# A change to a kernel

A Trainium2 kernel in raw Bass for eight cores. Each change is traced through the code before it is run; then its result is given, and at the end why.

## The inputs

From the reference program:

~~~python
kernel_name = 'mk_prb_d1_jaxref_1024_64761f'
def setup_inputs(seed: int = 0):
    np.random.seed(seed)
    _w = jnp.asarray
    def _L0_attn_setup():
        import jax, jax.numpy as jnp
        import numpy as np
        key = jax.random.key(seed)
        ks = jax.random.split(key, 5)
        B, T, D = (4, 4096, 1024)
        x = jax.random.normal(ks[0], (B, T, D), dtype=jnp.float32)
        Wqkv = jax.random.normal(ks[1], (D, 3 * D), dtype=jnp.float32) * D ** (-0.5)
        bqkv = jax.random.normal(ks[2], (3 * D,), dtype=jnp.float32) * 0.02
        Wout = jax.random.normal(ks[3], (D, D), dtype=jnp.float32) * D ** (-0.5)
        bout = jax.random.normal(ks[4], (D,), dtype=jnp.float32) * 0.02
        return {'x': x, 'Wqkv': Wqkv, 'bqkv': bqkv, 'Wout': Wout, 'bout': bout}
    _L0_attn_in = _L0_attn_setup()
    def _L0_ffn_setup():
        import jax, jax.numpy as jnp
        import numpy as np
        D_IN, D_HID = (1024, 4096)
        def _ternary(key, shape):
            return jax.random.randint(key, shape, -1, 2).astype(jnp.float32)
        def _tlin(x, w, s):
            return jnp.einsum('bsi,oi->bso', x, w) * s
        key = jax.random.key(seed)
        ks = jax.random.split(key, 12)
        inv = lambda fan: 1.0 / np.sqrt(fan).astype(np.float32)
        return {'x': jax.random.normal(ks[0], (4, 2048, D_IN), dtype=jnp.float32), 'w1_w': _ternary(ks[1], (D_HID, D_IN)), 'w1_s': jax.random.uniform(ks[2], (D_HID,), dtype=jnp.float32) * inv(D_IN), 'w2_w': _ternary(ks[3], (D_HID, D_IN)), 'w2_s': jax.random.uniform(ks[4], (D_HID,), dtype=jnp.float32) * inv(D_IN), 'h1_w': _ternary(ks[5], (D_HID, D_HID)), 'h1_s': jax.random.uniform(ks[6], (D_HID,), dtype=jnp.float32) * inv(D_HID), 'h2_w': _ternary(ks[7], (D_HID, D_HID)), 'h2_s': jax.random.uniform(ks[8], (D_HID,), dtype=jnp.float32) * inv(D_HID), 'w3_w': _ternary(ks[9], (D_IN, D_HID)), 'w3_s': jax.random.uniform(ks[10], (D_IN,), dtype=jnp.float32) * inv(D_HID)}
    _L0_ffn_in = _L0_ffn_setup()
    _d = {
        "L0_attn_x": _L0_attn_in["x"],
        "L0_attn_Wqkv": _L0_attn_in["Wqkv"],
        "L0_attn_bqkv": _L0_attn_in["bqkv"],
        "L0_attn_Wout": _L0_attn_in["Wout"],
        "L0_attn_bout": _L0_attn_in["bout"],
        "L0_ffn_w1_w": _L0_ffn_in["w1_w"],
        "L0_ffn_w1_s": _L0_ffn_in["w1_s"],
        "L0_ffn_w2_w": _L0_ffn_in["w2_w"],
        "L0_ffn_w2_s": _L0_ffn_in["w2_s"],
        "L0_ffn_h1_w": _L0_ffn_in["h1_w"],
        "L0_ffn_h1_s": _L0_ffn_in["h1_s"],
        "L0_ffn_h2_w": _L0_ffn_in["h2_w"],
        "L0_ffn_h2_s": _L0_ffn_in["h2_s"],
        "L0_ffn_w3_w": _L0_ffn_in["w3_w"],
        "L0_ffn_w3_s": _L0_ffn_in["w3_s"],
    }
    _x0 = _d["L0_attn_x"]
    _d["L0_attn_x"] = jax.random.normal(jax.random.fold_in(jax.random.key(seed), 1), (4, 4096, 1024), dtype=_x0.dtype)
    del _x0
    return _d
~~~

## The kernel

This version passes the check below. Parts that the changes do not touch are left out, as marked.

~~~python
import numpy as np
import ml_dtypes
import concourse.bass as bass
import concourse.mybir as mybir
from concourse.bass_utils import run_bass_kernel_spmd
from contextlib import ExitStack
F32 = mybir.dt.float32
BF16 = mybir.dt.bfloat16
F16 = mybir.dt.float16
AF = mybir.ActivationFunctionType
ALU = mybir.AluOpType
B, T, D, H = 4, 4096, 1024, 4096
NCORES = 8
TT = 1024
DC = D // 128
HC = H // 128
EPS = 1e-5
f32 = np.float32
TILES = [2, 3, 0, 1]
PIECES = [(0, 0, 512), (0, 512, 512), (1, 0, 1024), (2, 0, 1024), (3, 0, 1024)]
QP = (3, 4)
NORMS = [("k", 0), ("k", 1), ("k", 2), ("k", 3), ("q", 3), ("k", 4), ("q", 4)]
LAYER_GROUPS = [16, 16, 4]
LAYER_BASE = [0, 16, 32]
NG = 36
OPERAND = [
# ... lines 27 to 30 left out
RESULT = [{11: 7, 12: 8, 21: 9, 22: 10}, {11: 2, 12: 5, 21: 4, 22: 6}]
WO_FROM = 8
NR = 9
class Ring:
    def __init__(self):
        self.items = []
        self.at = {}
    def add(self, key):
        self.at[key] = len(self.items)
        self.items.append(key)
# ... lines 41 to 43 left out
        for kind in ("k", "q", "v"):
# ... lines 45 to 57 left out
def psum_order():
    place, before, last = {}, {}, {}
    def use(key, *banks):
        place[key] = banks
        before[key] = []
        for b in banks:
            if last.get(b) is not None and last[b] not in before[key]:
                before[key].append(last[b])
            last[b] = key
    def pair(n):
        return 2 * n, 2 * n + 1
    def stats(p):
        half = (p,) if p < 2 else (0, 1)
        use(("sum", p, 0), *[2 + h for h in half])
        use(("ssq", p, 0), *[4 + h for h in half])
    stats(0)
    for p, (_, lo, n) in enumerate(PIECES):
        half = (p,) if p < 2 else (0, 1)
        for oc in range(DC):
            if p < 2:
                use(("k", p, oc), (6, 7, 0, 1)[oc % 4])
            else:
                use(("k", p, oc), *pair((3, 0)[oc % 2]))
            if p < 4 and oc == (3 if p == 0 else 1):
                stats(p + 1)
        use(("kn", p, 0), *[4 + h for h in half])
        for oc in range(DC):
            if p in QP:
                use(("q", p, oc), *pair((3, 0, 1)[oc % 3]))
        if p in QP:
            use(("qn", p, 0), 2, 3)
        for oc in range(DC):
            if p < 2:
                use(("v", p, oc), (6, 7, 0, 1)[oc % 4])
            else:
                use(("v", p, oc), *pair((3, 0, 2 if p in QP else 1)[oc % 3]))
    for t in range(2):
        for n in range(HC):
            use(("w1", t, n), *pair((1, 2, 3, 0)[(2 * n) % 4]))
            use(("w2", t, n), *pair((1, 2, 3, 0)[(2 * n + 1) % 4]))
            if t == 0 and n % 2 and n // 2 >= WO_FROM:
                m = n - 1 - 2 * WO_FROM
                use(("wo", 0, m), *pair((1, 2, 3, 0)[m % 4]))
                use(("wo", 0, m + 1), *pair((1, 2, 3, 0)[(m + 1) % 4]))
        use(("st", t, 0), 0, 1)
        use(("st", t, 1), 2, 3)
    return place, before
def build_program():
    nc = bass.Bass("TRN2", target_bir_lowering=False, dynamic_dma_scratch_size=4096)
    x_hbm = nc.dram_tensor("x_fm", [D, T], F32, kind="ExternalInput").ap()
    wqkv = nc.dram_tensor("wqkv_t", [12, 128, 2048], F32, kind="ExternalInput").ap()
    wout = nc.dram_tensor("wout_t", [4, 128, 2048], F32, kind="ExternalInput").ap()
    w1 = nc.dram_tensor("w1_t", [16, 128, 2048], F32, kind="ExternalInput").ap()
    w2 = nc.dram_tensor("w2_t", [16, 128, 2048], F32, kind="ExternalInput").ap()
    h1 = nc.dram_tensor("h1_t", [64, 128, 2048], F32, kind="ExternalInput").ap()
    h2 = nc.dram_tensor("h2_t", [64, 128, 2048], F32, kind="ExternalInput").ap()
    w3 = nc.dram_tensor("w3_t", [16, 128, 2048], F32, kind="ExternalInput").ap()
    consts = nc.dram_tensor("consts", [128, 168], F32, kind="ExternalInput").ap()
    ones_h = nc.dram_tensor("ones_bf", [128, 128], BF16, kind="ExternalInput").ap()
    out_h = nc.dram_tensor("out_fm", [D, T // 2], F32, kind="ExternalOutput").ap()
    part_h = nc.dram_tensor("part_fm", [D, T // 2], F32).ap()
    xn1_h = nc.dram_tensor("xn1", [128, DC * TT], F16).ap()
    RING = ring_order()
    PLACE, BEFORE = psum_order()
    with ExitStack() as ctx:
        en = ctx.enter_context
        cst = en(nc.sbuf_tensor("cst", [128, 168], F32))
        ones_sb = en(nc.sbuf_tensor("ones_sb", [128, 128], BF16))
        kv_acc = en(nc.sbuf_tensor("kv_acc", [128, 8], F32))
        kvp = en(nc.sbuf_tensor("kvp", [128, 8], F32))
        blk = en(nc.sbuf_tensor("blk", [128, 11 * 8192], F16))
        ring = en(nc.sbuf_tensor("ring", [128, NR * 2048], F16))
        ta = en(nc.sbuf_tensor("ta", [128, 512], F32))
        tb = en(nc.sbuf_tensor("tb", [128, 512], F32))
        tu = en(nc.sbuf_tensor("tu", [128, 512], F32))
        ps = en(nc.psum_tensor("ps", [128, 4096], F32))
        BK, BV, BO, S1C, S2C, H1C, H2C, S3C = 8, 16, 24, 32, 64, 96, 128, 160
        def block(b, lo=0, n=8192):
            return blk[:, b * 8192 + lo:b * 8192 + lo + n]
        def chunk(b, c, n=1):
            return block(b, c * 512, n * 512)
        def f32_at(b, lo, n):
            return block(b, lo // 2, 2 * n).bitcast(F32)
        xs = [blk[:, j * 2048:(j + 1) * 2048].bitcast(F32) for j in range(10)]
        xb = [block(2, 4096 + j * 1024, 1024).bitcast(BF16) for j in range(2)]
# ... lines 143 to 155 left out
        xn_buf = [block(9), block(10)]
# ... lines 157 to 160 left out
        quads = blk[:, :].rearrange("p (b c t) -> p b c t", b=11, c=16)
        def rows(buf, c, n=TT):
            return buf[:, c * n:(c + 1) * n]
        def slot(pos, n=2048):
            return ring[:, (pos % NR) * 2048:(pos % NR) * 2048 + n]
        def area(key):
            banks = PLACE[key]
            return ps[:, banks[0] * 512:(banks[-1] + 1) * 512]
        def halves(key):
            return [ps[:, b * 512:(b + 1) * 512] for b in PLACE[key]]
        def seg(ap, p):
            _, lo, n = PIECES[p]
            return ap[:, lo:lo + n]
        def steps(ap, p):
            _, lo, n = PIECES[p]
            return [ap[:, c:c + 512] for c in range(lo, lo + n, 512)]
        def bank(k, G):
            n = {1: 0, 2: 0, 6: 1, 7: 1, 4: 1}.get(k, 2 + G % 2)
            return ps[:, n * 512:(n + 1) * 512]
        def sem(name):
            return en(nc.semaphore(name))
        s_ini, s_one = sem("s_ini"), sem("s_one")
        s_x = [sem(f"s_x{j}") for j in range(14)]
        s_w = [sem(f"s_w{j}") for j in range(NR)]
        s_xo = [sem(f"s_xo{j}") for j in range(4)]
        s_po = [sem(f"s_po{j}") for j in range(4)]
        s_save = sem("s_save")
        s_load = sem("s_load")
        s_pt = [sem(f"s_pt{j}") for j in range(8)]
        s_ot = [sem(f"s_ot{j}") for j in range(8)]
        s_sum, s_ssq, s_nrm, s_wo = sem("s_sum"), sem("s_ssq"), sem("s_nrm"), sem("s_wo")
        s_mm = {kind: sem("s_mm_" + kind) for kind in ("k", "q", "v", "w1", "w2")}
        s_P = {k: sem(f"s_P{k}") for k in range(1, 8)}
        s_take = {kind: sem("s_take_" + kind) for kind in ("k", "q", "v")}
        s_sqx, s_sqk = sem("s_sqx"), sem("s_sqk")
        s_u2, s_ln, s_rstd = sem("s_u2"), sem("s_ln"), sem("s_rstd")
        s_kln, s_rk, s_qln, s_rq = sem("s_kln"), sem("s_rk"), sem("s_qln"), sem("s_rq")
        s_sil, s_a = sem("s_sil"), sem("s_a")
        s_g = {q: sem(f"s_g{q}") for q in (11, 12, 21, 22)}
        s_set, s_xb, s_mean, s_var, s_ub = sem("s_set"), sem("s_xb"), sem("s_mean"), sem("s_var"), sem("s_ub")
        s_sqp, s_kp = sem("s_sqp"), sem("s_kp")
        s_na, s_xn, s_tp, s_tm, s_kv = sem("s_na"), sem("s_xn"), sem("s_tp"), sem("s_tm"), sem("s_kv")
        s_qs, s_qk, s_A, s_add = sem("s_qs"), sem("s_qk"), sem("s_A"), sem("s_add")
        s_S = {n: sem(f"s_S{n}") for n in range(1, 5)}
        s_T = {n: sem(f"s_T{n}") for n in range(1, 5)}
        s_b, s_u3, s_c22, s_c21, s_c12 = sem("s_b"), sem("s_u3"), sem("s_c22"), sem("s_c21"), sem("s_c12")
        s_y = {q: sem(f"s_y{q}") for q in (11, 12, 21, 22)}
        X_FILL = {}
        count = [0] * 10
        for p in range(5):
            for c in range(DC):
                if p < 2:
                    X_FILL[(p, c)] = (c - c % 2 if p else 10 + c // 2), 16
                    count[c] = 16 * (c % 2 == 0)
                else:
# ... lines 216 to 218 left out
        def x_slot(p, c):
            return xs[(PIECES[p][0] * DC + c) % 10]
        def x_landed(eng, p, c):
            j, value = X_FILL[(p, c)]
            eng.wait_ge(s_x[j], value)
            return seg(x_slot(p, c), p)
        def group_of(t, layer, j):
            return t * NG + LAYER_BASE[layer] + j
        def where(G):
            t, g = divmod(G, NG)
            layer = 0 if g < 16 else 1 if g < 32 else 2
            return t, layer, g - LAYER_BASE[layer]
        def result_count(G):
            t, layer, j = where(G)
            return t * 32 + LAYER_BASE[layer] + j + 1
        def y_count(G):
            t, layer, j = where(G)
            return t * 4 + j + 1
        def t_count(t, layer, q):
            return t * 12 + layer * 4 + q + 1
# ... lines 239 to 272 left out
        for pos, (kind, _, _) in enumerate(RING.items):
# ... lines 274 to 276 left out
        def landed(eng, key):
            pos = RING.at[key]
            eng.wait_ge(s_w[pos % NR], fills[pos])
            return slot(pos)
        def weight_source(kind, i, n):
            if kind in ("k", "q", "v"):
                return wqkv[{"q": 0, "k": 4, "v": 8}[kind] + n, :, :]
            if kind in ("w1", "w2", "wo"):
                return {"w1": w1, "w2": w2, "wo": wout}[kind][n, :, :]
            quarter = ("A11", "A21", "A22", "A12").index(kind)
            layer, j = where(n)[1:]
            return (h1, h2, w3)[layer][j * 4 + quarter, :, :]
        def pool_program(po):
            for pos, (kind, i, n) in enumerate(RING.items):
                if kind == "S1":
                    continue
                if pos == 0:
                    po.wait_ge(s_x[11], 16)
                if pos == 2:
                    po.wait_ge(s_x[4], 16)
                if pos >= NR:
                    po.wait_ge(*ring_done(pos - NR))
                    if RING.items[pos - NR][0] == "S1":
                        po.wait_ge(s_S[2], ring_done(pos - NR)[1])
                po.dma_start(out=slot(pos), in_=weight_source(kind, i, n)).then_inc(s_w[pos % NR], 16)
        def out_rows(j, q):
            return j + (4 if q in (21, 22) else 0)
        Y = [(t, j, q) for t in range(2) for j in range(4) for q in (11, 22, 21, 12)]
        Y_AT = {key: n for n, key in enumerate(Y)}
        def y_place(t, j, q):
            r, col = out_rows(j, q), t * TT + (512 if q in (12, 22) else 0)
            return slice(r * 128, (r + 1) * 128), slice(col, col + 512)
        def sp_program(sp):
            sp.dma_start(out=ones_sb[:, :], in_=ones_h).then_inc(s_one, 16)
            for p in range(2):
                if p == 1:
                    sp.dma_start(out=cst[:, :], in_=consts).then_inc(s_ini, 16)
                    sp.wait_ge(s_x[12], 16)
                t0 = TILES[0] * TT + p * 512
                for c in range(0, DC, 2):
                    sp.dma_start(out=blk[:, c * 2048:(c + 2) * 2048].bitcast(F32).rearrange("p (c t) -> p c t", c=2)
                                 [:, :, p * 512:(p + 1) * 512],
                                 in_=x_hbm[c * 128:(c + 2) * 128, t0:t0 + 512].rearrange("(c p) t -> p c t", c=2)
                                 ).then_inc(s_x[X_FILL[(p, c)][0]], 16)
            for p in range(2, 5):
                i = PIECES[p][0]
                for c in range(DC):
                    n = i * DC + c
                    if n >= 10:
                        sp.wait_ge(s_xn, n - 9 + DC)
                    sp.dma_start(out=xs[n % 10], in_=x_hbm[c * 128:(c + 1) * 128, TILES[i] * TT:(TILES[i] + 1) * TT]
                                 ).then_inc(s_x[n % 10], 16)
            sp.wait_ge(s_xn, 5 * DC)
            sp.dma_start(out=xn1_h, in_=xn_buf[1]).then_inc(s_save, 16)
            sp.wait_ge(s_save, 16)
            sp.wait_ge(s_mm["v"], 5 * DC)
            def load_x(n):
                t, c = divmod(n, DC)
                if n >= 4:
                    sp.wait_ge(s_po[n % 4], 16 * (n // 4))
                sp.dma_start(out=xo[n % 4], in_=x_hbm[c * 128:(c + 1) * 128, t * TT:(t + 1) * TT]
                             ).then_inc(s_xo[n % 4], 16)
            for n in range(3):
                load_x(n)
            for n in range(2 * DC):
                t, c = divmod(n, DC)
                sp.wait_ge(s_add, n + 1)
                sp.dma_start(out=part_h[c * 128:(c + 1) * 128, t * TT:(t + 1) * TT], in_=xo[n % 4]
                             ).then_inc(s_po[n % 4], 16)
                if n + 3 < 2 * DC:
                    load_x(n + 3)
            for j in range(4):
                sp.wait_ge(s_po[j], 64)
            def load_part(n):
                t, j, q = Y[n]
                r, col = y_place(t, j, q)
                sp.dma_start(out=pt[n % 8], in_=part_h[r, col]).then_inc(s_pt[n % 8], 16)
            for t in range(2):
                sp.wait_ge(s_P[7], group_of(t, 1, 15) + 1)
                if t == 0:
                    sp.wait_ge(s_P[2], group_of(0, 1, 15) + 1)
                    sp.dma_start(out=xn_buf[0], in_=xn1_h).then_inc(s_load, 16)
                for n in range(16 * t, 16 * t + 8):
                    load_part(n)
                for n in range(16 * t, 16 * t + 16):
                    _, j, q = Y[n]
                    r, col = y_place(t, j, q)
                    sp.wait_ge(s_y[q], t * 4 + j + 1)
                    sp.dma_start(out=out_h[r, col], in_=ot[n % 8]).then_inc(s_ot[n % 8], 16)
                    if n + 8 < 16 * t + 16:
                        load_part(n + 8)
            for j in range(8):
                sp.wait_ge(s_ot[j], 64)
        def pe_program(pe):
            def room(key):
                for old in BEFORE[key]:
                    if old[0] == "st":
                        products_taken(old)
                    else:
                        pe.wait_ge(*taken(old))
            def products_taken(key):
                last = group_of(key[1], 2, 3)
                if key[2] == 0:
                    pe.wait_ge(s_y[11], y_count(last))
                    pe.wait_ge(s_c21, last + 1)
                else:
                    pe.wait_ge(s_c12, last + 1)
            def stat_pair(p, j):
                J = p * 4 + j
                if j == 0:
                    room(("sum", p, 0))
                    room(("ssq", p, 0))
                pe.wait_ge(s_xb, J + 1)
                for out, src in zip(halves(("sum", p, 0)), steps(xb[J % 2], p)):
                    m = pe.matmul(out, ones_sb[:, :], src, start=(j == 0), stop=(j == 3))
                m.then_inc(s_sum, 1)
                pe.wait_ge(s_sqp, J + 1)
                for out, src in zip(halves(("ssq", p, 0)), steps(sq[J % 2], p)):
                    m = pe.matmul(out, ones_sb[:, :], src, start=(j == 0), stop=(j == 3))
                m.then_inc(s_ssq, 1)
            def norm_pair(kind, p, j):
                key = (kind + "n", p, 0)
                if j == 0:
                    room(key)
                J = NORMS.index((kind, p)) * 4 + j
                pe.wait_ge(s_kp, J + 1)
                for out, src in zip(halves(key), steps(kp[j], p)):
                    m = pe.matmul(out, ones_sb[:, :], src, start=(j == 0), stop=(j == 3))
                m.then_inc(s_nrm, 1)
            def out_tile(kind, p, oc):
                i = PIECES[p][0]
                w = landed(pe, (kind, i, oc // 2))
                room((kind, p, oc))
                for kc in range(DC):
                    if oc == 0 and kind == "k":
                        pe.wait_ge(s_xn, p * DC + kc + 1)
                    lo = kc * 256 + oc % 2 * 128
                    for out, src in zip(halves((kind, p, oc)), steps(rows(xn_buf[i % 2], kc), p)):
                        m = pe.matmul(out, w[:, lo:lo + 128], src, start=(kc == 0), stop=(kc == DC - 1))
                m.then_inc(s_mm[kind], 1)
            def first_tiles():
                for oc in range(4):
                    room(("k", 0, oc))
                w = [landed(pe, ("k", 0, oc // 2)) for oc in range(4)]
                for kc in range(DC):
                    if kc in (3, 5, 7):
                        stat_pair(1, kc // 2 - 1)
                    pe.wait_ge(s_xn, kc + 1)
                    for oc in range(4):
                        lo = kc * 256 + oc % 2 * 128
                        m = pe.matmul(halves(("k", 0, oc))[0], w[oc][:, lo:lo + 128],
                                      steps(rows(xn_buf[0], kc), 0)[0], start=(kc == 0), stop=(kc == DC - 1))
                        if kc == DC - 1:
                            m.then_inc(s_mm["k"], 1)
            def hidden1(t):
                xn = xn_buf[0]
                if t == 1:
                    pe.wait_ge(s_load, 16)
                for u in range(16):
                    a = landed(pe, ("w1", t, u))
                    b = landed(pe, ("w2", t, u))
                    for jo in range(2):
                        n = 2 * u + jo
                        for kind, w in (("w1", a), ("w2", b)):
                            p = halves((kind, t, n))
                            room((kind, t, n))
                            for kc in range(DC):
                                for h in range(2):
                                    m = pe.matmul(p[h], w[:, kc * 256 + jo * 128:kc * 256 + (jo + 1) * 128],
                                                  rows(xn, kc)[:, h * 512:(h + 1) * 512],
                                                  start=(kc == 0), stop=(kc == DC - 1))
                            m.then_inc(s_mm[kind], 1)
                    if t == 0 and u >= WO_FROM:
                        attention_out(*divmod(u - WO_FROM, 4))
            def attention_out(s, u):
                w = landed(pe, ("wo", s, u))
                for jo in range(2):
# ... lines 454 to 456 left out
                    for kc in range(DC):
                        if u == 0 and jo == 0:
                            pe.wait_ge(s_qk, s * DC + kc + 1)
                        for h in range(2):
                            m = pe.matmul(p[h], w[:, kc * 256 + jo * 128:kc * 256 + (jo + 1) * 128],
# ... lines 462 to 464 left out
            def product(k, G, w, first):
                t, layer, j = where(G)
                for kc in range(16):
                    if j == 0 and k in (1, 2, 3):
                        quad = {1: 11, 2: 21, 3: 22}[k]
                        if layer > 0:
                            pe.wait_ge(s_g[quad], t * 32 + LAYER_BASE[layer - 1] + kc + 1)
                        else:
                            pe.wait_ge(s_A, t * HC + 2 * kc + (1 if k == 1 else 2))
                    if j == 0 and k >= 4 and kc % 4 == 0:
                        pe.wait_ge(s_T[{4: 4, 5: 1, 6: 2, 7: 3}[k]], t_count(t, layer, kc // 4))
                    m = pe.matmul(bank(k, G), w[:, kc * 128:(kc + 1) * 128], chunk(OPERAND[layer][k], kc),
                                  start=(first and kc == 0), stop=(kc == 15),
                                  skip_group_check=not first)
                m.then_inc(s_P[k], 1)
            def finish(G):
                t, _, g = G // NG, 0, G % NG
                pe.wait_ge(s_u3, G + 1)
                product(4, G, slot(RING.at[("A22", t, g)]), False)
                pe.wait_ge(s_c22, G + 1)
                pe.wait_ge(s_S[4], G + 1)
                product(3, G, slot(RING.at[("A12", t, g)]), False)
# ... lines 487 to 510 left out
                product(2, G, landed(pe, ("A12", t, g)), False)
                pe.wait_ge(s_b, G + 1)
                pe.wait_ge(s_S[3], G + 1)
                product(7, G, slot(RING.at[("A21", t, g)]), False)
                if g == NG - 1:
                    finish(G)
            pe.wait_ge(s_one, 16)
            for j in range(4):
                stat_pair(0, j)
            first_tiles()
            stat_pair(1, 3)
            for oc in range(4, DC):
                out_tile("k", 0, oc)
            for oc in range(DC):
                out_tile("v", 0, oc)
                if oc >= 4:
                    norm_pair("k", 0, oc - 4)
            for p in range(1, 5):
                for oc in range(DC):
                    out_tile("k", p, oc)
                    if p < 4 and oc % 2:
                        stat_pair(p + 1, oc // 2)
                normed = "k"
                if p in QP:
                    for oc in range(DC):
                        out_tile("q", p, oc)
                        if oc < 4:
                            norm_pair("k", p, oc)
                    normed = "q"
                for oc in range(DC):
                    out_tile("v", p, oc)
                    if oc < 4:
                        norm_pair(normed, p, oc)
            for t in range(2):
                hidden1(t)
                for g in range(NG):
                    group(t * NG + g)
        def act_program(ac):
            def square_x(p, c):
                J = p * 4 + c // 2
                src = x_landed(ac, p, c)
                if c % 2 == 0 and J >= 2:
                    ac.wait_ge(s_ssq, J - 1)
                out = sq_odd[J % 2] if c % 2 else sq[J % 2]
                ac.activation(seg(out, p), src, AF.Square).then_inc(s_sqx, 1)
            def rstd(p):
                mean, r, u = seg(tmp_f, p), seg(rstd_b, p), seg(u_b, p)
                ac.wait_ge(s_mean, p + 1)
                ac.activation(u, mean, AF.Square).then_inc(s_u2, 1)
                ac.wait_ge(s_var, p + 1)
                ac.activation(r, r, AF.Ln, bias=f32(EPS)).then_inc(s_ln, 1)
                ac.wait_ge(s_ln, p + 1)
                ac.activation(r, r, AF.Exp, scale=f32(-0.5)).then_inc(s_rstd, 1)
            def take(kind, p, oc):
                i = PIECES[p][0]
                dst, bias0, value = {"k": (kbuf, BK, p * DC + oc + 1), "v": (vbuf, BV, p * DC + oc + 1),
                                     "q": (qbuf[i - 2], 0, (p - 3) * DC + oc + 1)}[kind]
                dst = seg(rows(dst, oc), p)
                if kind != "q" and i > 0:
                    ac.wait_ge(s_tp, (i - 1) * DC + oc + 1)
                ac.wait_ge(s_mm[kind], value)
                ac.activation(dst, area((kind, p, oc)), AF.Identity,
                              bias=cst[:, bias0 + oc:bias0 + oc + 1]).then_inc(s_take[kind], 1)
                if kind == "v":
                    return
                n, j = NORMS.index((kind, p)), oc // 2
                if oc % 2 == 0 and n > 0:
                    ac.wait_ge(s_nrm, n * 4 + j - 3)
                if oc % 2 and n * 4 + j > 0:
                    ac.wait_ge(s_kp, n * 4 + j)
                ac.wait_ge(s_take[kind], value)
                ac.activation(seg(kp_odd if oc % 2 else kp[j], p), dst, AF.Square).then_inc(s_sqk, 1)
            def inverse_norm(kind, p):
                dst, s_mid, s_out, value = {"k": (rstdn_b, s_kln, s_rk, p + 1),
                                            "q": (rq_b, s_qln, s_rq, p - 2)}[kind]
                dst = seg(dst, p)
                if kind == "k" and p > 1:
                    ac.wait_ge(s_kv, PIECES[p][0] * DC)
                if kind == "q" and p > 3:
                    ac.wait_ge(s_qs, DC)
                ac.wait_ge(s_nrm, NORMS.index((kind, p)) * 4 + 4)
                ac.activation(dst, area((kind + "n", p, 0)), AF.Ln).then_inc(s_mid, 1)
                ac.wait_ge(s_mid, value)
                ac.activation(dst, dst, AF.Exp, scale=f32(-0.5)).then_inc(s_out, 1)
            def gate(t):
                if t == 1:
                    ac.wait_ge(s_y[21], 4)
                    ac.wait_ge(s_y[12], 4)
                for n in range(HC):
                    v = t * HC + n
                    ac.wait_ge(s_mm["w1"], v + 1)
                    if n > 1:
                        ac.wait_ge(s_A, v - 1)
                    ac.activation(sil[n % 2], area(("w1", t, n)), AF.Silu,
                                  scale=cst[:, S1C + n:S1C + n + 1]).then_inc(s_sil, 1)
# ... lines 606 to 617 left out
            def rest(G):
                results(G, 22, tu[:, :], (s_c22, G + 1))
                results(G, 21, ta[:, :], (s_c21, G + 1))
            def group(G):
# ... lines 622 to 626 left out
                if g > 0:
                    if where(G - 1)[1] < 2:
                        ac.wait_ge(s_g[21], result_count(G - 1))
                    else:
                        ac.wait_ge(s_y[21], y_count(G - 1))
                else:
                    ac.wait_ge(s_A, (t + 1) * HC)
                ac.activation(ta[:, :], bank(1, G), AF.Identity).then_inc(s_a, 1)
                if g > 0:
                    results(G - 1, 12, tb[:, :], (s_c12, G))
                results(G, 11, bank(1, G), (s_P[2], G + 1))
            for c in range(DC):
                square_x(0, c)
            rstd(0)
            for c in range(DC):
                square_x(1, c)
            ac.wait_ge(s_ini, 16)
            for oc in range(DC):
                if oc == 3:
                    rstd(1)
                take("k", 0, oc)
            for oc in range(DC):
                take("v", 0, oc)
            inverse_norm("k", 0)
            for p in range(1, 5):
                for oc in range(DC):
                    take("k", p, oc)
                    if p < 4:
                        square_x(p + 1, oc)
                if p < 4:
                    rstd(p + 1)
                normed = "k"
                if p in QP:
                    for oc in range(DC):
                        take("q", p, oc)
                        if oc == 4:
                            inverse_norm("k", p)
                    normed = "q"
                for oc in range(DC):
                    take("v", p, oc)
                    if oc == 4:
                        inverse_norm(normed, p)
            for t in range(2):
                gate(t)
                for g in range(NG):
                    group(t * NG + g)
        def dve_program(ve):
            def stat_pair(p, j):
                J = p * 4 + j
                a = x_landed(ve, p, 2 * j)
                b = x_landed(ve, p, 2 * j + 1)
                if J >= 2:
                    ve.wait_ge(s_sum, J - 1)
                ve.tensor_tensor(seg(xb[J % 2], p), a, b, ALU.add).then_inc(s_xb, 1)
                ve.wait_ge(s_sqx, p * DC + 2 * j + 2)
                ve.tensor_tensor(seg(sq[J % 2], p), seg(sq[J % 2], p), seg(sq_odd[J % 2], p),
                                 ALU.add).then_inc(s_sqp, 1)
            def norm_pair(kind, p, j):
                n = NORMS.index((kind, p))
                ve.wait_ge(s_sqk, n * DC + 2 * j + 2)
                ve.tensor_tensor(seg(kp[j], p), seg(kp[j], p), seg(kp_odd, p), ALU.add).then_inc(s_kp, 1)
            def rstd(p):
                mean, r, u = seg(tmp_f, p), seg(rstd_b, p), seg(u_b, p)
                ve.wait_ge(s_sum, p * 4 + 4)
                if p:
                    ve.wait_ge(s_xn, p * DC)
                ve.tensor_scalar(mean, area(("sum", p, 0)), float(1.0 / D), None, ALU.mult).then_inc(s_mean, 1)
                ve.wait_ge(s_ssq, p * 4 + 4)
                ve.wait_ge(s_u2, p + 1)
                ve.scalar_tensor_tensor(r, area(("ssq", p, 0)), float(1.0 / D), u,
                                        ALU.mult, ALU.subtract).then_inc(s_var, 1)
                ve.wait_ge(s_rstd, p + 1)
                ve.tensor_mul(u, mean, r).then_inc(s_ub, 1)
                ve.wait_ge(s_ub, p + 1)
                if p >= 3:
                    ve.wait_ge(s_mm["v"], (p - 1) * DC)
            def normalise(p, c):
                k = p * DC + c
                a = seg(x_slot(p, c), p)
                ve.tensor_mul(a, a, seg(rstd_b, p)).then_inc(s_na, 1)
                ve.wait_ge(s_na, k + 1)
                ve.tensor_tensor(seg(rows(xn_buf[PIECES[p][0] % 2], c), p), a, seg(u_b, p),
                                 ALU.subtract).then_inc(s_xn, 1)
            def key_value(i, oc):
                j = i * DC + oc
                if oc == 0:
                    ve.wait_ge(s_rk, i + 2)
                ve.wait_ge(s_take["k"], j + 1 + DC)
                ve.wait_ge(s_take["v"], j + 1 + DC)
                if j:
                    ve.wait_ge(s_tm, j)
                ve.tensor_mul(prod, rows(kbuf, oc), rows(vbuf, oc)).then_inc(s_tp, 1)
                ve.wait_ge(s_tp, j + 1)
                ve.scalar_tensor_tensor(prod, prod, 1.0, rstdn_b, ALU.mult, ALU.mult,
                                        accum_out=kvp[:, oc:oc + 1]).then_inc(s_tm, 1)
                ve.wait_ge(s_tm, j + 1)
                ve.tensor_add(kv_acc[:, oc:oc + 1], kv_acc[:, oc:oc + 1], kvp[:, oc:oc + 1]).then_inc(s_kv, 1)
            def scale_by_norm(s):
                ve.wait_ge(s_rq, s + 1)
                for oc in range(DC):
                    ve.tensor_mul(rows(qbuf[s], oc), rows(qbuf[s], oc), rq_b).then_inc(s_qs, 1)
            def scale_by_kv():
                ve.wait_ge(s_kv, 4 * DC)
                ve.wait_ge(s_qs, 2 * DC)
                for s in range(2):
                    for oc in range(DC):
                        ve.tensor_scalar(rows(qbuf[s], oc), rows(qbuf[s], oc), kv_acc[:, oc:oc + 1], None,
                                         ALU.mult).then_inc(s_qk, 1)
            def t_sum(n, t, layer, q):
                o = OPERAND[layer]
                count = t_count(t, layer, q)
                if n == 1:
# ... lines 739 to 750 left out
            def gate(t):
                for n in range(HC):
                    v = t * HC + n
                    j, upper = divmod(n, 2)
                    ve.wait_ge(s_mm["w2"], v + 1)
                    ve.wait_ge(s_sil, v + 1)
                    o = OPERAND[0]
                    two = (o[2], o[3]) if upper else (o[1], o[5])
                    ve.scalar_tensor_tensor(quads[:, two[0]:two[1] + 1:two[1] - two[0], j, :],
                                            area(("w2", t, n)).rearrange("p (h t) -> p h t", h=2),
                                            cst[:, S2C + n:S2C + n + 1],
                                            sil[n % 2].rearrange("p (h t) -> p h t", h=2),
                                            ALU.mult, ALU.mult).then_inc(s_A, 1)
                    if t == 0 and upper and j < 8:
                        key_value(3, j)
                        if j == 7:
                            scale_by_kv()
                    sums = {8: 0, 9: 1, 11: 2, 15: 3} if t == 0 else {3: 0, 7: 1, 11: 2, 15: 3}
                    if upper and j in sums:
                        if t == 1 and j == 3:
                            for m in range(8):
                                ve.wait_ge(s_ot[m], 32)
                        ve.wait_ge(s_A, v + 1)
                        for m in range(1, 5):
                            t_sum(m, t, 0, sums[j])
                    if t == 0 and upper and j >= WO_FROM:
                        attention_out(2 * (j - WO_FROM))
            def attention_out(first):
                for n in range(first, first + 2):
                    ve.wait_ge(s_wo, n + 1)
                    ve.wait_ge(s_xo[n % 4], 16 * (n // 4 + 1))
                    c = n % DC
                    ve.scalar_tensor_tensor(xo[n % 4], area(("wo", 0, n)), cst[:, BO + c:BO + c + 1],
                                            xo[n % 4], ALU.add, ALU.add).then_inc(s_add, 1)
# ... lines 785 to 796 left out
            def rest_22(G):
                ve.wait_ge(s_P[7], G + 1)
                if G % NG > 0:
                    prev = G - 1
                    if where(prev)[1] < 2:
                        ve.wait_ge(s_g[22], result_count(prev))
                    else:
                        ve.wait_ge(s_y[22], y_count(prev))
                ve.tensor_tensor(tu[:, :], bank(7, G), ta[:, :], ALU.add).then_inc(s_u3, 1)
                ve.wait_ge(s_u3, G + 1)
                ve.tensor_tensor(tu[:, :], bank(5, G), tu[:, :], ALU.add).then_inc(s_c22, 1)
                output(G, 22, tu[:, :], (s_c22, G + 1))
            def rest_21_12(G):
                ve.wait_ge(s_P[4], G + 1)
                ve.tensor_tensor(ta[:, :], bank(4, G), ta[:, :], ALU.add).then_inc(s_c21, 1)
                output(G, 21, ta[:, :], (s_c21, G + 1))
                ve.wait_ge(s_P[3], G + 1)
                ve.tensor_tensor(tb[:, :], bank(3, G), tb[:, :], ALU.add).then_inc(s_c12, 1)
                output(G, 12, tb[:, :], (s_c12, G + 1))
            def group(G):
# ... lines 817 to 863 left out
                output(G, 11, bank(1, G), (s_P[2], G + 1))
                if j == 0 and layer > 0:
                    for q in range(2, 4):
                        t_sum(4, t, layer, q)
                if layer < 2 and j % 4 == 0 and j > 0:
                    ve.wait_ge(s_g[11], result_count(G - 1))
                    ve.wait_ge(s_g[12], result_count(G - 1))
                    t_sum(1, t, layer + 1, j // 4 - 1)
                if g == NG - 1:
                    rest_22(G)
                    rest_21_12(G)
            ve.memset(kv_acc[:, :], 0.0).then_inc(s_set, 1)
            ve.wait_ge(s_set, 1)
            for j in range(4):
                stat_pair(0, j)
            rstd(0)
            for c in range(DC):
                normalise(0, c)
                if c % 2:
                    stat_pair(1, c // 2)
            rstd(1)
            for c in range(DC):
                normalise(1, c)
                if c % 2:
                    norm_pair("k", 0, c // 2)
            for p in range(1, 5):
                for oc in range(DC):
                    if p > 1:
                        key_value(p - 2, oc)
                    if oc % 2:
                        if p < 4:
                            stat_pair(p + 1, oc // 2)
                        norm_pair("k", p, oc // 2)
                if p < 4:
                    rstd(p + 1)
                for c in range(DC):
                    if p < 4:
                        normalise(p + 1, c)
                    if p in QP and c % 2:
                        norm_pair("q", p, c // 2)
                if p in QP:
                    scale_by_norm(p - 3)
            ve.wait_ge(s_ini, 16)
# ... lines 907 to 917 left out
def _prep_shared(inp):
    a = {k: np.ascontiguousarray(np.asarray(v, dtype=np.float32)) for k, v in inp.items()}
    def in_out_tile(wT, n_uo):
        arr = wT.reshape(8, 128, n_uo, 256).transpose(2, 1, 0, 3)
        return np.ascontiguousarray(arr.reshape(n_uo, 128, 2048))
    def halves(w):
        return w.reshape(2, 16, 128, -1).transpose(1, 0, 2, 3).reshape(w.shape)
    def quarters(w):
        n = w.shape[0] // 256
        arr = w.reshape(2, n, 128, 2, 16, 128).transpose(1, 0, 3, 5, 4, 2)
        arr = arr.reshape(n, 4, 128, 2048)[:, [0, 2, 3, 1]]
        return np.ascontiguousarray(arr.reshape(n * 4, 128, 2048))
# ... lines 930 to 938 left out
    def by_half(s):
        return s.reshape(2, 16, 128).transpose(1, 0, 2).reshape(32, 128).T
# ... lines 941 to 951 left out
def _prep_x(x, core):
    b, h = core // 2, core % 2
    xt = np.asarray(x[b], dtype=np.float32).T
    own = xt[:, h * 2048:(h + 1) * 2048]
    other = xt[:, (1 - h) * 2048:(2 - h) * 2048]
    return np.ascontiguousarray(np.concatenate([own, other], axis=1))
# ... lines 958 to 974 left out
~~~

## The check

Each version is built for the chip and then run in the instruction-level simulator with its race detector on. The run must end, and the outputs must be finite and agree with the reference within bounds. A version can fail by a data race, a semaphore race, a deadlock, NaN or inf, wrong values, a read of memory that it has not written, or a refusal by the build. The simulator fills memory that was never written with NaN and refuses most reads of bytes that still belong to an earlier tile.

## Change 1, to the kernel above

~~~diff
--- before.py
+++ after.py
@@ -71,26 +71,32 @@
         use(("sum", p, 0), *[2 + h for h in half])
         use(("ssq", p, 0), *[4 + h for h in half])
     stats(0)
-    for p, (_, lo, n) in enumerate(PIECES):
-        half = (p,) if p < 2 else (0, 1)
+    for oc in range(DC):
+        use(("k", 0, oc), (6, 7, 0, 1)[oc % 4])
+        if oc == 3:
+            stats(1)
+    use(("kn", 0, 0), 4)
+    for oc in range(DC):
+        use(("k", 1, oc), (6, 7, 0, 1)[oc % 4])
+        if oc == 4:
+            stats(2)
+    for p in range(2):
         for oc in range(DC):
-            if p < 2:
-                use(("k", p, oc), (6, 7, 0, 1)[oc % 4])
-            else:
-                use(("k", p, oc), *pair((3, 0)[oc % 2]))
-            if p < 4 and oc == (3 if p == 0 else 1):
+            use(("v", p, oc), (6, 7, 0)[oc % 3])
+            if p == 0 and oc == 4:
+                use(("kn", 1, 0), 1)
+    for p in range(2, 5):
+        for oc in range(DC):
+            use(("k", p, oc), *pair((3, 0)[oc % 2]))
+            if p < 4 and oc == 2:
                 stats(p + 1)
-        use(("kn", p, 0), *[4 + h for h in half])
-        for oc in range(DC):
-            if p in QP:
-                use(("q", p, oc), *pair((3, 0, 1)[oc % 3]))
-        if p in QP:
-            use(("qn", p, 0), 2, 3)
-        for oc in range(DC):
-            if p < 2:
-                use(("v", p, oc), (6, 7, 0, 1)[oc % 4])
-            else:
-                use(("v", p, oc), *pair((3, 0, 2 if p in QP else 1)[oc % 3]))
+        for kind in "qv" if p in QP else "v":
+            for oc in range(DC):
+                use((kind, p, oc), *pair((3, 0, 2 if kind == "v" and p in QP else 1)[oc % 3]))
+                if oc == 2 and kind == ("q" if p in QP else "v"):
+                    use(("kn", p, 0), 4, 5)
+                if oc == 2 and kind == "v" and p in QP:
+                    use(("qn", p, 0), 2, 3)
     for t in range(2):
         for n in range(HC):
             use(("w1", t, n), *pair((1, 2, 3, 0)[(2 * n) % 4]))
@@ -124,7 +130,7 @@
         cst = en(nc.sbuf_tensor("cst", [128, 168], F32))
         ones_sb = en(nc.sbuf_tensor("ones_sb", [128, 128], BF16))
         kv_acc = en(nc.sbuf_tensor("kv_acc", [128, 8], F32))
-        kvp = en(nc.sbuf_tensor("kvp", [128, 8], F32))
+        kvp = en(nc.sbuf_tensor("kvp", [128, 32], F32))
         blk = en(nc.sbuf_tensor("blk", [128, 11 * 8192], F16))
         ring = en(nc.sbuf_tensor("ring", [128, NR * 2048], F16))
         ta = en(nc.sbuf_tensor("ta", [128, 512], F32))
@@ -197,7 +203,7 @@
         s_kln, s_rk, s_qln, s_rq = sem("s_kln"), sem("s_rk"), sem("s_qln"), sem("s_rq")
         s_sil, s_a = sem("s_sil"), sem("s_a")
         s_g = {q: sem(f"s_g{q}") for q in (11, 12, 21, 22)}
-        s_set, s_xb, s_mean, s_var, s_ub = sem("s_set"), sem("s_xb"), sem("s_mean"), sem("s_var"), sem("s_ub")
+        s_xb, s_mean, s_var, s_ub = sem("s_xb"), sem("s_mean"), sem("s_var"), sem("s_ub")
         s_sqp, s_kp = sem("s_sqp"), sem("s_kp")
         s_na, s_xn, s_tp, s_tm, s_kv = sem("s_na"), sem("s_xn"), sem("s_tp"), sem("s_tm"), sem("s_kv")
         s_qs, s_qk, s_A, s_add = sem("s_qs"), sem("s_qk"), sem("s_A"), sem("s_add")
@@ -311,7 +317,7 @@
             for p in range(2):
                 if p == 1:
                     sp.dma_start(out=cst[:, :], in_=consts).then_inc(s_ini, 16)
-                    sp.wait_ge(s_x[12], 16)
+                    sp.wait_ge(s_w[1], 16)
                 t0 = TILES[0] * TT + p * 512
                 for c in range(0, DC, 2):
                     sp.dma_start(out=blk[:, c * 2048:(c + 2) * 2048].bitcast(F32).rearrange("p (c t) -> p c t", c=2)
@@ -414,18 +420,18 @@
                     for out, src in zip(halves((kind, p, oc)), steps(rows(xn_buf[i % 2], kc), p)):
                         m = pe.matmul(out, w[:, lo:lo + 128], src, start=(kc == 0), stop=(kc == DC - 1))
                 m.then_inc(s_mm[kind], 1)
-            def first_tiles():
+            def first_tiles(p):
                 for oc in range(4):
-                    room(("k", 0, oc))
+                    room(("k", p, oc))
                 w = [landed(pe, ("k", 0, oc // 2)) for oc in range(4)]
                 for kc in range(DC):
-                    if kc in (3, 5, 7):
-                        stat_pair(1, kc // 2 - 1)
-                    pe.wait_ge(s_xn, kc + 1)
+                    if p == 1 and kc >= 4 and kc % 2 == 0:
+                        norm_pair("k", 0, kc // 2)
+                    pe.wait_ge(s_xn, p * DC + kc + 1)
                     for oc in range(4):
                         lo = kc * 256 + oc % 2 * 128
-                        m = pe.matmul(halves(("k", 0, oc))[0], w[oc][:, lo:lo + 128],
-                                      steps(rows(xn_buf[0], kc), 0)[0], start=(kc == 0), stop=(kc == DC - 1))
+                        m = pe.matmul(halves(("k", p, oc))[0], w[oc][:, lo:lo + 128],
+                                      steps(rows(xn_buf[0], kc), p)[0], start=(kc == 0), stop=(kc == DC - 1))
                         if kc == DC - 1:
                             m.then_inc(s_mm["k"], 1)
             def hidden1(t):
@@ -517,30 +523,49 @@
             pe.wait_ge(s_one, 16)
             for j in range(4):
                 stat_pair(0, j)
-            first_tiles()
+            first_tiles(0)
+            stat_pair(1, 0)
+            out_tile("k", 0, 4)
+            stat_pair(1, 1)
+            stat_pair(1, 2)
+            out_tile("k", 0, 5)
             stat_pair(1, 3)
+            out_tile("k", 0, 6)
+            out_tile("k", 0, 7)
+            norm_pair("k", 0, 0)
+            norm_pair("k", 0, 1)
+            first_tiles(1)
             for oc in range(4, DC):
-                out_tile("k", 0, oc)
-            for oc in range(DC):
-                out_tile("v", 0, oc)
-                if oc >= 4:
-                    norm_pair("k", 0, oc - 4)
-            for p in range(1, 5):
+                out_tile("k", 1, oc)
+                if oc % 2 == 0:
+                    stat_pair(2, oc // 2 - 2)
+            for p in range(2):
+                for oc in range(DC):
+                    out_tile("v", p, oc)
+                    if p == 0 and oc in (1, 3):
+                        stat_pair(2, oc // 2 + 2)
+                    if p == 0 and oc >= 4:
+                        norm_pair("k", 1, oc - 4)
+            for p in range(2, 5):
                 for oc in range(DC):
                     out_tile("k", p, oc)
-                    if p < 4 and oc % 2:
-                        stat_pair(p + 1, oc // 2)
+                    if p < 4 and oc in (2, 4, 6):
+                        stat_pair(p + 1, oc // 2 - 1)
                 normed = "k"
                 if p in QP:
                     for oc in range(DC):
                         out_tile("q", p, oc)
-                        if oc < 4:
-                            norm_pair("k", p, oc)
+                        if p < 4 and oc == 0:
+                            stat_pair(p + 1, 3)
+                        if 2 <= oc < 6:
+                            norm_pair("k", p, oc - 2)
                     normed = "q"
                 for oc in range(DC):
                     out_tile("v", p, oc)
-                    if oc < 4:
-                        norm_pair(normed, p, oc)
+                    if p not in QP and oc == 0:
+                        stat_pair(p + 1, 3)
+                    if 2 <= oc < 6:
+                        norm_pair(normed, p, oc - 2)
             for t in range(2):
                 hidden1(t)
                 for g in range(NG):
@@ -585,7 +610,7 @@
                                             "q": (rq_b, s_qln, s_rq, p - 2)}[kind]
                 dst = seg(dst, p)
                 if kind == "k" and p > 1:
-                    ac.wait_ge(s_kv, PIECES[p][0] * DC)
+                    ac.wait_ge(s_tm, PIECES[p][0] * DC)
                 if kind == "q" and p > 3:
                     ac.wait_ge(s_qs, DC)
                 ac.wait_ge(s_nrm, NORMS.index((kind, p)) * 4 + 4)
@@ -638,33 +663,46 @@
             for c in range(DC):
                 square_x(0, c)
             rstd(0)
-            for c in range(DC):
+            for c in range(4):
                 square_x(1, c)
             ac.wait_ge(s_ini, 16)
             for oc in range(DC):
-                if oc == 3:
+                if oc == 6:
                     rstd(1)
                 take("k", 0, oc)
+                if oc < 2:
+                    square_x(1, 2 * oc + 4)
+                    square_x(1, 2 * oc + 5)
+            inverse_norm("k", 0)
+            for oc in range(DC):
+                square_x(2, oc)
+                take("k", 1, oc)
             for oc in range(DC):
                 take("v", 0, oc)
-            inverse_norm("k", 0)
-            for p in range(1, 5):
+                if oc == 4:
+                    rstd(2)
+            inverse_norm("k", 1)
+            for oc in range(DC):
+                take("v", 1, oc)
+            for p in range(2, 5):
                 for oc in range(DC):
-                    take("k", p, oc)
                     if p < 4:
                         square_x(p + 1, oc)
-                if p < 4:
-                    rstd(p + 1)
+                    take("k", p, oc)
                 normed = "k"
                 if p in QP:
                     for oc in range(DC):
                         take("q", p, oc)
-                        if oc == 4:
+                        if p < 4 and oc == 0:
+                            rstd(p + 1)
+                        if oc == 6:
                             inverse_norm("k", p)
                     normed = "q"
                 for oc in range(DC):
                     take("v", p, oc)
-                    if oc == 4:
+                    if p not in QP and oc == 0:
+                        rstd(p + 1)
+                    if oc == 6:
                         inverse_norm(normed, p)
             for t in range(2):
                 gate(t)
@@ -718,15 +756,17 @@
                 ve.tensor_mul(prod, rows(kbuf, oc), rows(vbuf, oc)).then_inc(s_tp, 1)
                 ve.wait_ge(s_tp, j + 1)
                 ve.scalar_tensor_tensor(prod, prod, 1.0, rstdn_b, ALU.mult, ALU.mult,
-                                        accum_out=kvp[:, oc:oc + 1]).then_inc(s_tm, 1)
-                ve.wait_ge(s_tm, j + 1)
-                ve.tensor_add(kv_acc[:, oc:oc + 1], kv_acc[:, oc:oc + 1], kvp[:, oc:oc + 1]).then_inc(s_kv, 1)
+                                        accum_out=kvp[:, j:j + 1]).then_inc(s_tm, 1)
             def scale_by_norm(s):
                 ve.wait_ge(s_rq, s + 1)
                 for oc in range(DC):
                     ve.tensor_mul(rows(qbuf[s], oc), rows(qbuf[s], oc), rq_b).then_inc(s_qs, 1)
             def scale_by_kv():
-                ve.wait_ge(s_kv, 4 * DC)
+                ve.wait_ge(s_tm, 4 * DC)
+                ve.tensor_add(kvp[:, 0:16], kvp[:, 0:16], kvp[:, 16:32]).then_inc(s_kv, 1)
+                ve.wait_ge(s_kv, 1)
+                ve.tensor_add(kv_acc[:, :], kvp[:, 0:8], kvp[:, 8:16]).then_inc(s_kv, 1)
+                ve.wait_ge(s_kv, 2)
                 ve.wait_ge(s_qs, 2 * DC)
                 for s in range(2):
                     for oc in range(DC):
@@ -872,28 +912,34 @@
                 if g == NG - 1:
                     rest_22(G)
                     rest_21_12(G)
-            ve.memset(kv_acc[:, :], 0.0).then_inc(s_set, 1)
-            ve.wait_ge(s_set, 1)
             for j in range(4):
                 stat_pair(0, j)
             rstd(0)
             for c in range(DC):
                 normalise(0, c)
-                if c % 2:
-                    stat_pair(1, c // 2)
+            for j in range(4):
+                stat_pair(1, j)
+            norm_pair("k", 0, 0)
+            norm_pair("k", 0, 1)
             rstd(1)
             for c in range(DC):
                 normalise(1, c)
-                if c % 2:
-                    norm_pair("k", 0, c // 2)
-            for p in range(1, 5):
+                if c in (1, 2):
+                    norm_pair("k", 0, c + 1)
+            for j in range(4):
+                stat_pair(2, j)
+                norm_pair("k", 1, j)
+            rstd(2)
+            for c in range(DC):
+                normalise(2, c)
+            for p in range(2, 5):
                 for oc in range(DC):
-                    if p > 1:
-                        key_value(p - 2, oc)
-                    if oc % 2:
-                        if p < 4:
-                            stat_pair(p + 1, oc // 2)
-                        norm_pair("k", p, oc // 2)
+                    key_value(p - 2, oc)
+                    if oc % 2 == 0 and p < 4:
+                        stat_pair(p + 1, oc // 2)
+                    if oc in (3, 5, 7):
+                        norm_pair("k", p, oc // 2 - 1)
+                norm_pair("k", p, 3)
                 if p < 4:
                     rstd(p + 1)
                 for c in range(DC):
~~~

### Trace

1. The hunks, in order.
 - `psum_order`: new bank sequence for pieces 0 to 4; `stats(1)` after k0 oc3, `stats(2)` after k1 oc4, `stats(p+1)` at oc 2; kn0 on bank 4, kn1 on bank 1, later kn on 4,5 and qn on 2,3.
 - `kvp` grows from 8 to 32 columns (96 bytes a partition); `s_set` goes.
 - SP: the wait before piece 1's loads becomes `s_w[1] >= 16`.
 - PE: `first_tiles(p)` runs for both pieces; stat and norm pairs move.
 - ACT: `inverse_norm` waits `s_tm` instead of `s_kv`; `square_x`, `rstd`, `take` move.
 - DVE: `key_value` writes `kvp[:, j]`; `scale_by_kv` sums; memset removed; new order.

2. Does SP's `s_w[1]` wait close a cycle? Pool position 0 waits `s_x[11]`, position 2 waits `s_x[4]`; position 1 has no wait of its own. `X_FILL[(0,c)]` is 10+c//2, so `s_x[11]` comes from piece 0's second load, issued before the wait. Position 1 lands, then SP issues piece 1, whose c=4 load raises `s_x[4]`. No cycle. The value 16 is the first fill of slot 1; a second fill needs position 10 ≥ NR, after position 1 is consumed.

3. PSUM order against PE order, opening. Place list: sum0/ssq0 on 2,4; k0 oc0..3 on 6,7,0,1; stats(1) on 3,5; k0 oc4..7 on 6,7,0,1; kn0 on 4; k1 oc0..3 on 6,7,0,1, and oc4; stats(2) on 2,3,4,5; k1 oc5..7. PE: stat 0, first_tiles(0), stat 1 between oc4 and oc6, kn0 pairs 0,1, first_tiles(1) with pairs 2,3 at kc 4,6, then oc4 with stat_pair(2,0). kn0 on bank 4 follows ssq0, read by DVE's `s_var`. stats(2) on 4 waits for kn0's reader, on 2 for sum0's, on 3 and 5 for sum1/ssq1. `taken` is left out, but its mapping by key is not altered by the diff.

4. Next: v0 oc0..7 on 6,7,0 by oc%3, kn1 on bank 1 after oc4. Bank 1's last user before kn1 is k1 oc7. PE issues kn1 pair 0 after v0 oc4: same order. v1 oc0..7 on 6,7,0: oc0 follows v0 oc6 on 6; v0 oc7 is on 7, v1 oc1 on 7. BEFORE covers this. k2 oc0 on pair(3)=6,7 and oc1 on 0,1 (kn1 and v1). stats(3) after k2 oc2: PE `stat_pair(3,0)` after oc 2. Good.

5. Piece 2 is not in QP: v2 on pairs 3,0,1; kn2 on 4,5 at oc 2. stats(3) lies on 2..5; its last pair is issued after v2 oc0. v2 oc2 uses pair 1 = 2,3, after sum3, and PE issues it after that pair. kn2 starts after v2 oc2 on PE: consistent. k3: 6,7 / 0,1; stats(4) after oc2 on 2..5, last pair after q3 oc0. q3 oc2 uses 2,3 after sum4; kn3 on 4,5 after ssq4; v3 oc2 uses pair 2 = 4,5 after kn3; qn3 on 2,3 after q oc5's use of pair 1 (q oc 2, 5). PE q: `norm_pair("k",3,..)` at oc 2..5. Piece 4 likewise. Then w1 begins on 2,3 after qn4.

6. Is there a wait cycle in the opening? DVE: stat(0), rstd(0), normalise(0), stat_pair(1,0..3), norm(k,0,0), (k,0,1), rstd(1). stat_pair(1,0) (J=4) waits `s_sum >= 3`: met. J=6 waits `s_sum >= 5`, PE's stat_pair(1,0), after first_tiles(0), needing `s_xn` 8: issued earlier. J=7 needs 6. PE's stat_pair(1,1) comes after `out_tile k0 oc4`, whose room needs take k0 oc0. ACT: square_x(1,0..3), then take k0 oc0, then square_x(1,4),(1,5), take oc1, square_x(1,6),(1,7). square_x(1,4), J=6, waits `s_ssq >= 5`: stat_pair(1,0), before oc4 on PE. It needs `s_sqp` 5 from DVE, met by squares 0 and 1. square_x(1,6), J=7, waits `s_ssq >= 6`: PE stat_pair(1,1), after oc4, which needs take oc0 on bank 6. Done before. Closes.

7. ACT also squares into `kp_odd`: take k0 oc1 has n*4+j = 0. Take oc2: no nrm wait for n=0; take oc3, j=1, waits `s_kp >= 1`: DVE norm(k,0,0), after stat_pair(1,3), which needs `s_sqx` 16: ACT square_x(1,7), after take oc1. Fine. Take oc5 waits `s_kp` 2: norm(k,0,1) needs `s_sqk` 4, by oc3. ACT oc6: rstd(1) first, waits `s_mean` 2: DVE rstd(1) needs `s_sum` 8, PE stat_pair(1,3) after out_tile oc5, whose bank 7 needs take oc1; fine. rstd's `s_xn >= 8` met. ACT `s_var` needs `s_ssq` 8, same pair. ACT take oc7 waits `s_kp` 3: DVE norm pair 2 at c==1 in normalise(1), needs `s_sqk` 6 from oc5: passed. Pair 3 at c==2 needs `s_sqk` 8, oc7. Closes.

8. PE first_tiles(1) room needs k0 oc4..7 taken: ACT take oc7 comes after normalise(1,1). PE norm_pair 0,1 precede, needing `s_kp` 2. At kc=4 pair 2 has `s_kp` 3. ACT inverse_norm(k,0) needs `s_nrm` 4: PE kc 6. Then ACT square_x(2,0), J=8, waits `s_ssq >= 7`: met. square_x(2,oc) for oc=4, J=10, waits `s_ssq >= 9`: PE stat_pair(2,0) after k1 oc4; ACT has taken k1 oc0..3 by then, freeing bank 6. It needs DVE stat 2,0 with squares 0,1. But room for stats(2) includes kn0's reader, inverse_norm, done. square_x(2,6) waits `s_ssq >= 10`: stat_pair(2,1), after k1 oc6 on bank 0, needing take k1 oc2. Good.

9. DVE there alternates stat_pair(2,j) and norm_pair(k,1,j). stat_pair(2,2), J=10, waits `s_sum` 9. norm(k,1,1) needs `s_sqk` 12 from take k1 oc3. stat_pair(2,2) needs sqx 22, ACT square_x(2,5) before take oc5. Take k1 oc0 (n=1, j=0) waits `s_nrm >= 1`; oc1 waits `s_kp` 4; oc3 waits `s_kp` 5, norm(k,1,0), after stat_pair(2,0); oc5 waits 6, norm(k,1,1); oc7 waits `s_kp` 7, after stat_pair(2,2), which needs `s_sum` 9. stat_pair(2,3) needs `s_sum` 10 and squares to (2,7). Fine. PE stat_pair(2,2), (2,3) after v0 oc1, oc3: room for v0 oc0 on 6 needs k1 oc4; v0 oc1 on 7 needs k1 oc5; v0 oc2 on 0 needs k1 oc6; oc3 on 6 needs take v0 oc0. ACT rstd(2) after take v0 oc4; v0 oc4's room needs v0 oc1. Closes. DVE rstd(2) waits `s_sum` 12 and `s_xn` 16.

10. `rstd_b`/`u_b`/`tmp_f` reuse: DVE rstd's `s_xn` wait precedes mean, and ACT waits `s_mean`. xs slots: `sp` waits `s_xn >= n-9+DC`; piece 2's n=8,9 go without, x slot n=10 waits `s_xn` 9, which is piece 1's normalise of slot 0. Square and sums of pieces 0,1 read slot 0 before that normalise. Piece 2's rstd precedes normalise(2), so all stat reads are done. Does `stat_pair(2,j)` need x for n=15, requiring `s_xn` 14, normalise(1,5)? Issued before: closes.

11. xn_buf[1] for i=1 (piece 2), with `s_mm["v"]` required only for p≥3: buffer 10 may overlap xs only if laid so; slots cover blk 0 to 20480, blocks 0 to 2.5. normalise(2) writes block 10, first use. rstd(3) waits `s_mm["v"] >= 16`, v1 done, before writing block 9. DVE reaches rstd(3) after key_value(0,·).

12. key_value(0,oc) on DVE at p=2: oc 0 waits `s_rk >= 2`, inverse_norm(k,1) on ACT, after v0 takes, needing `s_nrm` 8 (PE kn1 pairs after v0 oc4..7). `s_take["v"] >= 9+oc` is v1. ACT take v1 follow. ACT k2 take oc0 with i=1 waits `s_tp >= 1`; DVE key_value(0,0) before. ACT square_x(3,0): J=12 waits `s_ssq` 11: done. square_x(3,4), J=14 waits `s_ssq` 13: PE stat_pair(3,0) after k2 oc2. DVE stat_pair(3,0) at oc 0 needs squares (3,0),(3,1); the latter sits after take k2 oc0, needing `s_tp` 1: done. At DVE oc=2, stat_pair(3,1) needs sqx 28: square(3,3), after take k2 oc2, needing `s_tp` 3: key_value(0,2) is before. Take oc1 needs `s_kp` 8, done. Take oc3 waits `s_kp` 9: norm(k,2,0) at DVE oc 3. DVE oc=3 norm needs `s_sqk` from oc1. At oc=4, stat_pair(3,2) needs square(3,5), after take k2 oc4 (`s_tp` 5: done), after take oc3 (`s_kp` 9: done); `s_sum` 13. At oc 6 stat_pair(3,3) needs square(3,7), after take oc6; take oc5 waits `s_kp` 10, norm pair 1 at DVE oc 5. `s_sum` 14: PE stat_pair(3,1) after k2 oc4 with room from take oc2. Square(3,6), J=15, waits `s_ssq` 14. Closes. Take oc7 waits `s_kp` 11: norm(k,2,2) at DVE oc 7, then norm 3.

13. x for piece 3: n=16..23, n=23 waits `s_xn` 22, normalise(2,5), before. Piece 4: n=31 waits 30, normalise(3,5), done before p=3's loop. kp[j] rewritten by k2: take oc0 waits `s_nrm` 5; for q3 (n after k3) even oc waits `s_nrm` n*4+j-3. q3 oc0 waits k3's `s_nrm` pair 0, issued by PE after q3 oc2. q3 oc0..2 use pairs 3,0,1: PE reaches oc2 without ACT q takes, needing k3 oc6, oc7 taken and sum4 read. The sum4 reader is DVE rstd(4), whose `s_u2` needs ACT rstd(4), placed after take q3 oc0. Take q3 oc0 does its activation, then waits `s_nrm >= ` k3 pair 0, which PE issues after q3 oc2. q3 oc2's room needs sum4's taker.

14. Is that taker `s_mean` or later? DVE mean needs only `s_sum` 20 (PE stat_pair(4,3) after q3 oc0) and `s_xn`; it issues before the `s_u2` wait, so `s_mean` is reached. However norm_pair(k,3,0) needs room on 4,5, whose old key is ssq4, read by DVE's `scalar_tensor_tensor` with `s_var`. That read waits `s_u2 >= 5`, produced by ACT rstd(4), which sits after take("q",3,0). ACT in take q3 oc0 blocks on `s_nrm >= n*4+0-3`.

15. Numbers: NORMS index of ("q",3) is 4, so the wait is `s_nrm >= 13`. Earlier k0,k1,k2 give 12; k3 pair 0 is the 13th. PE issues it after q3 oc2, with `room(("kn",3,0))` on banks 4,5, last users ssq4. PE waits for ssq4's reader; DVE waits `s_u2 >= 5`; ACT waits `s_nrm >= 13`. rstd order on ACT: `take("q",3,0)` then `if p < 4 and oc == 0: rstd(p + 1)`. The cycle is closed. Could banks 4,5 belong to another key last? After stats(4) at k3 oc 2, q3 uses 6,7,0,1,2,3; kn3 is placed at q oc 2. So ssq4 is the predecessor. `taken` is unseen, but any completion of DVE's ssq4 read follows the `s_u2` wait.

16. Piece 2's counterpart: rstd(3) follows take v2 oc0, which returns before any `s_nrm` wait, so no cycle there. In the older code rstd(4) stood before the q takes.

17. Remaining places: `kvp` columns 0 to 31 are all written before the sums; `kv_acc` is written in full, so the lost memset is harmless; the sums are chained by `s_kv` 1 and 2.

18. Forecast: a deadlock in piece 3 among ACT (`s_nrm` 13), PE (`room` of kn3) and DVE (`s_u2` 5), certain on every schedule.

Verdict before the run: it deadlocks (chance of passing: 4 in 100).

### Result

The version deadlocked.

~~~text
DeadlockException: Deadlock detected!
simulate(): machine quiescent with 5 timeline(s) still parked — deadlock:
  Core 0: ACT waits for PE, PE waits for DVE, DVE waits for ACT.
  Core 0: ACT is stuck at I-17382 (EventSemaphore, just before kernel.py:607): s_nrm (Sem153) is 12 and must be >= 13. PE I-1264 (Matmult, kernel.py:410) would add 1, but comes 3 instructions after I-1261, where PE is stuck; 15 more instructions would add to it.
  Core 0: PE is stuck at I-1261 (EventSemaphore, just before kernel.py:410): s_var (Sem187) is 4 and must be >= 5. DVE I-14291 (TensorScalarPtr, kernel.py:734) would add 1, but comes 1 instruction after I-14290, where DVE is stuck.
  Core 0: DVE is stuck at I-14290 (EventSemaphore, just before kernel.py:734): s_u2 (Sem172) is 4 and must be >= 5. ACT I-17386 (Activation, kernel.py:584) would add 1, but comes 4 instructions after I-17382, where ACT is stuck.
  Core 0: PL is stuck at I-18558 (EventSemaphore, just before kernel.py:307): s_mm_q (Sem156) is 3 and must be >= 4. PE I-1282 (Matmult, kernel.py:421) would add 1, but comes 21 instructions after I-1261, where PE is stuck; 12 more instructions would add to it.
  Core 0: SP is stuck at I-103 (EventSemaphore, just before kernel.py:336): s_xn (Sem192) is 32 and must be >= 40. DVE I-14298 (TensorTensor, kernel.py:746) would add 1, but comes 8 instructions after I-14290, where DVE is stuck; 7 more instructions would add to it.
~~~

## Trying a fix

Steps 13 to 15 found this cycle: ACT needs `s_nrm` 13 (at 12), PE needs `s_var` 5 (at 4), DVE needs `s_u2` 5 (at 4). With the other waits and the buffers as they are, a repair must issue the Square of ACT's `rstd(4)` before the square half of `take("q", 3, 0)`. Step 16 clears piece 2's `v` branch.

~~~diff
--- before.py
+++ after.py
@@ -693,7 +693,7 @@
                 if p in QP:
                     for oc in range(DC):
-                        take("q", p, oc)
                         if p < 4 and oc == 0:
                             rstd(p + 1)
+                        take("q", p, oc)
                         if oc == 6:
                             inverse_norm("k", p)
~~~

ACT's `rstd(4)` needs `s_mean` 5, hence `s_sum` 20 from PE's `stat_pair(4, 3)` behind q3 oc0. That tile only needs k3 oc6 taken, and the pair needs squares already issued, so `s_u2` and `s_var` reach 5 and kn3 can start. No count or buffer changes. Walking pieces 3 and 4 onward finds no further cycle; the remaining risk is a race or ring release in left-out lines that the deadlock hid. Chance of passing: 88 in 100.

The patched version passed the check.

The run confirms that the cycle is gone and that the check meets no later fault; the patched version was not run on a chip. The patch cures the fault and keeps the change, giving up only the take of q3 oc 0 ahead of `rstd(4)`. "That tile only needs k3 oc6 taken" is false: `out_tile` also waits for its weights through `landed`. The "must" holds only while kn3 follows ssq4 on banks 4 and 5.

## Why change 1 failed

The rule comes from the code and the message: an engine must not wait for a product that in turn needs a step standing later in that engine's own program.

Before the change, ACT called `rstd(p + 1)` ahead of the whole q loop, so the reader of the ssq banks could finish before any take waited for kn3.

On a chip the same waits could never be met (not run); the Trainium skill's page on debugging hangs names unsatisfiable semaphore waits as a cause.

The trace in hindsight. The forecast was right, and steps 14 and 15 decided it. Two side remarks are false, without effect on the forecast. Step 3 puts all of stat 1 between oc4 and oc6, but `stat_pair(1, 0)` stands before `out_tile("k", 0, 4)`. Step 8 puts take k0 oc7 after normalise(1,1), but only the square in that take waits for `s_kp` 3, after the activation that raises `s_take`.

Step 13 first named the sum4 reader as the block; step 14 corrected this to the ssq4 reader.

Steps 3 and 15 rested on `taken`, which is left out; the message settles that kn3's room waits on `s_var`. Step 11 rested on a buffer layout partly left out; the patched version keeps those lines and passed. The trace named no second fault.

To carry over. When a step is moved behind a wait in its engine's program, check whether what the wait needs depends, through the other engines, on the moved step. Here the link was two PSUM banks that kn3 takes over from ssq4. List each engine's program order around the wait.
